# A change to a kernel

A Trainium2 kernel in raw Bass. Each change is traced through the code before it is run; then its result is given, and at the end why.

## The kernel

This version passes the check below. Parts that the changes do not touch are left out, as marked.

~~~python
from contextlib import ExitStack
import concourse.bass as bass
from concourse import mybir
ALU = mybir.AluOpType
ACT = mybir.ActivationFunctionType
AXX = mybir.AxisListType.X
F32 = mybir.dt.float32
F32R = mybir.dt.float32r
BF16 = mybir.dt.bfloat16
I32 = mybir.dt.int32
U32 = mybir.dt.uint32
ds = bass.ds
P = 128
LN_EPS = 1e-5
CAPACITY_FACTOR = 1.25
TOP_K = 2
GN = 8
GROUPS = P // GN
CPG = 3
WINDOWS = ((0, 6), (2, 8), (5, 8))
ROWS = GROUPS * CPG
STEPS = 4
SG = GROUPS // STEPS
SC = SG * CPG
SEGS = 2
ROUNDS = 4
RUNS = 8 * ROUNDS
U = 9
PARTS = ((0, 3), (3, 6), (6, 9))
RANGE = 48
def edge_columns(E):
    assert RANGE % (2 * SC) == 0
    return -(-(-(-E // P)) // RANGE) * RANGE
def padded_edges(E):
    return P * edge_columns(E) + max(P * U, edge_columns(E))
def gnn_ffn_kernel(nc, a, out, E):
    x, src, dst, pairs = a["x"], a["src"], a["dst"], a["pairs"]
    N, D = out.shape
    NX, _, F = a["W1"].shape
    T = -(-N // P)
    REST = N - (T - 1) * P
    KD, KF = D // P, F // P
    COLS = edge_columns(E)
    EDGES = P * COLS
    KEYS = GN * T
    SHIFT = 9
    THIRD = (1 << SHIFT) // CPG + 1
    assert all(r // CPG == r * THIRD >> SHIFT for r in range(ROWS))
    MID = KEYS // 2
    WIN = [(lo * T, hi * T) for lo, hi in WINDOWS]
    WIN_AT = [sum(hi - lo for lo, hi in WIN[:j]) * SG for j in range(CPG + 1)]
    HSTEPS = COLS // SC
    SEG = COLS // SEGS
    POS_BITS = SEG.bit_length()
    LOW_BITS = 6
    RSTEPS = -(-SEGS * RUNS // (2 * SC)) * 2
    NRANGE = COLS // RANGE
    BATCH = P * U
    MAXB = -(-EDGES // BATCH) + 1
    BIG = float(EDGES)
    CAP = float(-(-N * CAPACITY_FACTOR // NX))
    GT = 3
    NG = (T - 1) // GT
    CF = TOP_K * KF
    assert T % 2 == 1 and T == NG * GT + 1 and NG % 2 == 0
    assert T * P << POS_BITS < 1 << 24 and COLS % SEGS == 0 and SEG < 1 << (LOW_BITS + 8)
    assert HSTEPS % 2 == 0 and STEPS % 2 == 0 and KEYS <= 512 and MID <= 256
    assert WIN[0][0] == 0 and WIN[1][1] == WIN[2][1] == KEYS and WIN[1][0] <= WIN[0][1]
    x1_dram = nc.dram_tensor("x1_dram", (T * P, D), F32, kind="Internal").ap()
    starts_dram = nc.dram_tensor("starts_dram", (T, GROUPS), I32, kind="Internal").ap()
    h_table = nc.dram_tensor("h_table", (T * P, 2 * D), F32, kind="Internal").ap()
    with ExitStack() as ctx:
        def sb(name, shape, dt=F32):
            return ctx.enter_context(nc.sbuf_tensor(name, shape, dt))
        def sem(name):
            return ctx.enter_context(nc.semaphore(name))
        ident = sb("ident", [P, P])
        ident_r = sb("ident_r", [P, P], F32R)
        iota = sb("iota", [P, P])
        iota_src = sb("iota_src", [P, P, SC], BF16)
        iota_key = sb("iota_key", [P, KEYS, SG], BF16)
        order = sb("order", [ROWS, ROWS], BF16)
        ones = sb("ones", [P, P])
        zero = sb("zero", [P, P])
        dinv = sb("dinv", [P, T])
        eps = sb("eps", [P, 1])
# ... lines 87 to 91 left out
        W = sb("W", [P, KD, D])
# ... lines 93 to 95 left out
        before = sb("before", [T, T])
# ... lines 97 to 123 left out
        neg_mean = sb("neg_mean", [P, T])
        xsq = sb("xsq", [P, T])
# ... lines 126 to 129 left out
        rstd = sb("rstd", [P, T])
        shift = sb("shift", [P, T])
        stats = sb("stats", [P, 6])
        xin = sb("xin", [P, 2, D])
        x1 = sb("x1", [P, 2, D])
        zst = sb("zst", [P, 2, D])
# ... lines 136 to 145 left out
        WORD = 4
        TAB_AT = nc.sbuf_usable_end - (T * 2 * D + 2 * P * T) * WORD
        TAB_AT -= TAB_AT % 64
        ADJ_AT = TAB_AT + T * 2 * D * WORD
        REGION_END = ADJ_AT + 2 * P * T * WORD
        assert nc.sbuf_base <= TAB_AT, (nc.sbuf_base, TAB_AT)
        def tenants(at, end=REGION_END):
            place_at = [at]
            def take(name, shape, dt=F32):
                size = 2 if dt == BF16 else WORD
                for n in shape[1:]:
                    size *= n
                t = nc.alloc_sbuf_tensor_at(name, shape, dt, offset=place_at[0])
                place_at[0] += -(-size // 64) * 64
                assert place_at[0] <= end
                return t
            return take
        tab = tenants(TAB_AT)("tab", [P, T, 2 * D], F32R)
        room = tenants(ADJ_AT)
        adj = [room(f"adj{k}", [P, P * T], F32R) for k in range(2)]
        xs = tenants(ADJ_AT)("xs", [P, T, D])
        room = tenants(TAB_AT, ADJ_AT)
# ... lines 168 to 173 left out
        runs_i = room("runs_i", [P, SEGS, RUNS + 1], I32)
        run_pos = room("run_pos", [P, SEGS, RUNS + 1], I32)
        run_int = [room(f"run_int{i}", [P, SEGS, RUNS], I32) for i in range(6)]
        run_val = room("run_val", [P, 4, RSTEPS * SC], BF16)
        low_i = room("low_i", [P, COLS], I32)
        high_i = room("high_i", [P, COLS], I32)
        low7 = room("low7", [P, COLS], BF16)
        high = room("high", [P, COLS], BF16)
        unused = room("unused", [P, T, D], BF16)
        xn, xnT = x1, zst
        room = tenants(ADJ_AT)
        rows = room("rows", [P, U, 2 * D])
        onehot = room("onehot", [P, U, P])
        dst_gen = room("dst_gen", [P, COLS], I32)
        hit = room("hit", [P, T, NRANGE])
        cand = room("cand", [P, T, NRANGE])
        gmin, gmax, gpos = (room(n, [P, NRANGE]) for n in ("gmin", "gmax", "gpos"))
        lim = room("lim", [P, 2, T])
        span = room("span", [T, 4])
# ... lines 193 to 199 left out
        room = tenants(TAB_AT)
# ... lines 201 to 216 left out
        banks = [ctx.enter_context(nc.psum_tensor(f"bank{i}", [P, 512], F32)) for i in range(8)]
        h_ps, turn_ps, deg = banks[0:2], banks[2:4], banks[4]
        cum_ps, off_ps, flag_ps = banks[5], banks[6], banks[7]
        adj_ps, acc, zsum, rt_ps = banks[0:SG], banks[4:6], banks[6], banks[7]
        edge_ps = banks[7][:, 0:2 * ROWS]
        lim_ps = banks[0:2]
        table_ps = [banks[2][0:1, 128 * k:128 * k + T] for k in range(3)]
        zt_ps, h1_ps, y_ps = banks[0:2], banks[2:6], banks[6:8]
        held = sem("held")
        consts = sem("consts")
        x_parts = [(0, 12), (12, 24), (24, 36), (36, T)]
        x_in = [sem(f"x_in{i}") for i in range(len(x_parts))]
        edges_in = sem("edges_in")
        weights_in = sem("weights_in")
        dve_pro = sem("dve_pro")
        xstat = sem("xstat")
        sd_made = sem("sd_made")
        xn_ready = sem("xn_ready")
        xn_turned = sem("xn_turned")
        xnT_ready = sem("xnT_ready")
# ... lines 237 to 250 left out
        lo_made = sem("lo_made")
# ... lines 252 to 305 left out
        res_free = sem("res_free")
        N_CONSTS = 20 + CPG
        N_WEIGHTS = 16 * 7
        EPI = 8
        NORM = 4
        PREP = 2
        ROUTE_IX, ROUTE_W, ROUTE_WTS, ROUTE_W1, ROUTE_END = 18, 23, 24, 26, 29
        MARKS = 9
        FOUND = MARKS + SEGS * (2 * ROUNDS - 1) + 2
        DEG = FOUND + 12 + 2
        DINV = DEG + 1
        CUM = DINV + 11
        RSTD = CUM + 2
        STARTS = CUM + 1
        G_LIM, G_SPAN = 9, 15
        block = ctx.enter_context(nc.Block())
        def hold(eng, semaphore, value):
            eng.wait_ge(semaphore, value)
            eng.sem_inc(held, 1)
        def tile(buf, t):
            return buf[:, ds(t, 1), :].rearrange("p o d -> p (o d)")
        def is_dense(eng):
            eng.wait_ge(flag_ready, 1)
            return eng.value_load(flag[0:1, 0:1], min_val=0, max_val=EDGES + 4 * T * GROUPS) == 0
        def by_runs(eng):
            eng.wait_ge(runs_flag_ready, 1)
            return eng.value_load(runs_flag[0:1, 0:1], min_val=0, max_val=EDGES + P * SEGS) == 0
        def block_edges(eng, d):
            return (eng.value_load(table[0:1, 0, ds(d, 1)], min_val=0, max_val=EDGES),
                    eng.value_load(table[0:1, 1, ds(d, 1)], min_val=1, max_val=MAXB),
                    eng.value_load(table[0:1, 2, ds(d, 1)], min_val=0, max_val=MAXB * T))
        def x1_group(g, n):
            return x1_dram[ds(g * (GT * P), n * P), :].rearrange("(t p) d -> p t d", p=P)
        @block.sync
        def _(sp):
# ... lines 341 to 344 left out
            for i, (lo, hi) in enumerate(x_parts):
                sp.dma_start(xs[:, lo:hi, :], x[lo * P:hi * P, :].rearrange("(t p) d -> p t d", p=P)).then_inc(x_in[i], 16)
            sp.dma_start(W[:, :, :], a["W"].rearrange("(k p) n -> p k n", p=P)).then_inc(weights_in, 16)
            sp.dma_start(Wr[:, :, :], a["Wr"].rearrange("(k p) n -> p k n", p=P)).then_inc(weights_in, 16)
            sp.dma_start(br[:, :], a["br"].rearrange("(o n) -> o n", o=1)).then_inc(weights_in, 16)
            for buf, name in ((bias_bc, "b"), (slope_bc, "prelu_a"), (gamma_bc, "gamma"), (beta_bc, "beta")):
                sp.dma_start(buf[:, :], a[name].rearrange("(o n) -> o n", o=1).to_broadcast([P, D])).then_inc(weights_in, 16)
            sp.wait_ge(dve_pro, STARTS)
            sp.dma_start(starts_dram[:, :], starts[:, :]).then_inc(starts_out, 16)
            sp.wait_ge(starts_out, 16)
# ... lines 355 to 357 left out
                def load_edges(d, k):
                    hold(sp, raw_free, d + 1)
                    for g in range(GROUPS):
                        e = nc.s_assert_within(sp.value_load(starts_row[0:1, ds(d * GROUPS + g, 1)]), 0, EDGES,
                                               skip_runtime_bounds_check_because="counts of edges sum to at most all of them")
                        sp.dma_start(raw[g * CPG:(g + 1) * CPG, k, :, :].rearrange("j p s -> j (p s)"),
                                     pairs[ds(e, P * CPG), :].rearrange("(j p) s -> j (p s)", j=CPG)).then_inc(raw_in[k], 16)
# ... lines 365 to 368 left out
            with sp.Else():
                sp.wait_ge(lo_made, T + 2)
                sp.dma_start(dst_gen[:, :], dst[0:EDGES].rearrange("(p c) -> p c", p=P)).then_inc(g_dst_in, 16)
                sp.dma_start(h_table.rearrange("(t p) d -> p t d", p=P), tab[:, :, :].bitcast(F32)).then_inc(h_stored, 16)
                sp.wait_ge(table_ready, 1)
                with sp.Fori(0, T) as d:
                    start, n, first = block_edges(sp, d)
                    with sp.Fori(0, n) as j:
                        b = first + j
                        at = nc.s_assert_within(start + j * BATCH, 0, EDGES, skip_runtime_bounds_check_because="a block's last batch starts before its last edge")
                        def edges(t, lo, hi):
                            return t[ds(at, BATCH)].rearrange("(p u) -> p u", u=U)[:, lo:hi]
                        for h, (lo, hi) in enumerate(PARTS):
                            sp.wait_ge(slot_free, b * U + hi)
                            sp.dma_start(src_ix[h][:, :], edges(src, lo, hi)).then_inc(src_in[h], 16)
                            if h == 0:
                                sp.wait_ge(dst_free, b + 1)
# ... lines 386 to 396 left out
            def store(t, kk, n):
                sp.wait_ge(done, t * 2 + (2 * GT * 2 + 2))
                sp.dma_start(out[ds(t * P, n), :], res[0:n, kk, :]).then_inc(res_stored, 16)
                sp.wait_ge(res_stored, t * 16 + 16)
                sp.sem_inc(res_free, 1)
# ... lines 402 to 406 left out
        def _(pool):
# ... lines 408 to 431 left out
            def load_tile(d, k):
                g.dma_start(xin[:, k, :], x[ds(d * P, P), :]).then_inc(tile_in[k], 16)
            pool.sem_inc(low_biased, 1)
            pool.sem_inc(zsum_done, 2)
            g.memset(zacc[:, :], 0.0).then_inc(zacc_clear, 1)
            pool.wait_ge(zacc_clear, 1)
            def add_bias(d):
                hold(pool, low_kept, d + 3)
                pool.wait_ge(epi, d * EPI + (EPI + 1))
                g.tensor_tensor(low_b[:, :], low[:, :], bias_bc[:, :], ALU.add).then_inc(low_biased, 1)
            def store_x1(d, k):
                hold(pool, epi, d * EPI + (2 * EPI + 4))
                g.dma_start(x1_dram[ds(d * P, P), :], x1[:, k, :]).then_inc(x1_stored[k], 16)
            def finish_x1(k, stored):
                hold(pool, x1_stored[k], stored)
                pool.sem_inc(x1_out, 1)
            def add_z(d, k, n):
                hold(pool, zsum_done, d + 2)
                pool.wait_ge(epi, d * EPI + 3 * EPI)
                g.tensor_tensor(zacc[0:n, :], zacc[0:n, :], zst[0:n, k, :], ALU.add).then_inc(zsum_done, 1)
            with pool.If(is_dense(pool)):
                def ends(d, k, turn, ahead=True):
                    add_bias(d)
                    add_z(d - 1, 1 - k, P)
                    store_x1(d, k)
                    if ahead:
                        load_tile(d + 2, k)
                    finish_x1(k, turn * 16 + 16)
                load_tile(0, 0)
                load_tile(1, 1)
                add_bias(0)
                store_x1(0, 0)
                load_tile(2, 0)
                finish_x1(0, 16)
                with pool.Fori(0, T // 2 - 1) as i:
                    ends(i * 2 + 1, 1, i)
                    ends(i * 2 + 2, 0, i + 1)
                ends(T - 2, 1, T // 2 - 1, False)
                ends(T - 1, 0, T // 2, False)
                add_z(T - 1, 0, REST)
            with pool.Else():
                pool.wait_ge(lo_made, T + 2)
                for buf, pattern, m in ((gpos, [[RANGE, NRANGE]], COLS), (block_node, [[P, T]], 0), (batch_starts, [[BATCH, MAXB]], 0)):
                    g.iota(buf[:, :], pattern, base=0, channel_multiplier=m, allow_small_or_imprecise_dtypes=True).then_inc(g_consts, 1)
# ... lines 476 to 498 left out
            def bc(row, n):
                return row[:, :].rearrange("p (o d) -> p o d", o=1).to_broadcast([P, n, D])
            def prepare(gr, k, n, ahead):
                hold(pool, done, gr * (2 * GT) + 2 * GT)
                hold(pool, z_made, gr * GT + n)
                g.tensor_tensor(zb[:, k, 0:n, :], zf[:, k, 0:n, :], bc(b2w, n), ALU.add).then_inc(prep, 1)
                g.tensor_tensor(x1b[:, k, 0:n, :], x1f[:, k, 0:n, :], bc(beta_bc, n), ALU.add).then_inc(prep, 1)
                if ahead:
                    hold(pool, prep, gr * PREP + 3 * PREP)
                    g.dma_start(x1f[:, k, 0:ahead, :], x1_group(gr + 2, ahead)).then_inc(x1_in[k], 16)
            def power(t):
                hold(pool, norm, t * NORM + 3 * NORM)
                g.tensor_tensor(rstdf[:, ds(t, 1)], vare[:, ds(t, 1)], neg_half[:, :], ALU.pow).then_inc(pow_ready, 1)
# ... lines 512 to 517 left out
            def powers_and_next(gr, k, n, ahead):
                for m in range(GT):
                    power(gr * GT + m)
                prepare(gr + 2, k, n, ahead)
# ... lines 522 to 530 left out
        def _(dve):
            v = nc.vector
            pro = [0]
            def step(ins):
                pro[0] += 1
                ins.then_inc(dve_pro, 1)
            def settled():
                dve.wait_ge(dve_pro, pro[0])
            dve.sem_inc(raw_free, 2)
            dve.sem_inc(epi, 2 * EPI)
# ... lines 541 to 591 left out
            settled()
            v.tensor_copy(ident_r[:, :], ident[:, :]).then_inc(consts, 1)
            v.tensor_scalar(first_key[:, :], block_key[:, :], row_key[:, :], None, ALU.add).then_inc(decoded, 1)
            dve.wait_ge(runs_checked, 1)
            v.tensor_copy(runs_flag[:, :], flag_ps[0:1, 8:9]).then_inc(runs_flag_ready, 1)
            def one_hot(hot, numbers, values):
                n, c = hot.shape[1], hot.shape[2]
                return v.tensor_tensor(hot, numbers, values.rearrange("p (o c) -> p o c", o=1).to_broadcast([P, n, c]), ALU.is_equal)
            with dve.If(by_runs(dve)):
                def run_step(c, k):
                    cols = ds(c * SC, SC)
                    dve.wait_ge(counted, c + 1)
                    one_hot(hot_run[k][:, 2], iota_src[:, 0:T, :], run_val[:, 1, cols]).then_inc(run_hit, 1)
                    one_hot(hot_src[:, k, :, :], iota_src[:, :, :], run_val[:, 0, cols]).then_inc(ones_ready, 1)
                    dve.wait_ge(run_hit, c + 1)
                    for i in range(2):
                        v.tensor_tensor(hot_run[k][:, i], hot_run[k][:, 2],
                                        run_val[:, 2 + i, cols].rearrange("p (o c) -> p o c", o=1).to_broadcast([P, T, SC]), ALU.mult).then_inc(ones_ready, 1)
                with dve.Fori(0, RSTEPS // 2) as i:
                    run_step(i * 2, 0)
                    run_step(i * 2 + 1, 1)
            with dve.Else():
                def degree_step(c, k):
                    dve.wait_ge(counted, c + 1)
                    one_hot(hot_src[:, k, :, :], iota_src[:, :, :], low7[:, ds(c * SC, SC)]).then_inc(ones_ready, 1)
                    one_hot(hot_blk[k], iota_src[:, 0:T, :], high[:, ds(c * SC, SC)]).then_inc(ones_ready, 1)
                v.tensor_scalar(low_i[:, :], dst_all[:, 0:COLS], P - 1, None, ALU.bitwise_and).then_inc(gen_hist, 1)
                v.tensor_scalar(high_i[:, :], dst_all[:, 0:COLS], P.bit_length() - 1, None, ALU.logical_shift_right).then_inc(gen_hist, 1)
                dve.wait_ge(gen_hist, 2)
                v.tensor_copy(low7[:, :], low_i[:, :]).then_inc(gen_hist, 1)
                v.tensor_copy(high[:, :], high_i[:, :]).then_inc(gen_hist, 1)
                dve.wait_ge(gen_hist, 4)
                with dve.Fori(0, HSTEPS // 2) as i:
                    degree_step(i * 2, 0)
                    degree_step(i * 2 + 1, 1)
            dve.wait_ge(deg_ready, 1)
            step(v.tensor_copy(deg_sb[:, :], deg[:, 0:T]))
            settled()
            step(v.tensor_tensor(deg_sb[:, :], deg_sb[:, :], deg[:, T:2 * T], ALU.add))
            assert pro[0] == DEG
            dve.wait_ge(sd_made, 1)
            step(v.reciprocal(dinv[:, :], sd[:, :]))
            assert pro[0] == DINV
            dve.wait_ge(cum_made, 1)
            step(v.tensor_copy(cum[:, :], cum_ps[0:T, 0:4 * GROUPS + 1]))
# ... lines 637 to 648 left out
            assert pro[0] == STARTS
            v.tensor_copy(flag[:, :], flag_ps[0:1, 0:1]).then_inc(flag_ready, 1)
            dve.sem_inc(lo_made, 2)
            dve.wait_ge(sd_made, 2)
            step(v.reciprocal(rstd[:, :], sd1[:, :]))
            assert pro[0] == RSTD
            settled()
            def normalise(t, k):
                dve.wait_ge(xn_turned, t + 1)
                v.tensor_scalar(xn[:, k, :], tile(xs, t), neg_mean[:, ds(t, 1)], rstd[:, ds(t, 1)], ALU.add, ALU.mult).then_inc(xn_ready, 1)
            def low_part(t, k):
                dve.wait_ge(hi_made, t + 1)
                v.scalar_tensor_tensor(out=tile(tab, t)[:, D:2 * D], in0=h_ps[k][:, 0:D], scalar=dinv[:, ds(t, 1)],
                                       in1=tile(tab, t)[:, 0:D].bitcast(F32), op0=ALU.mult, op1=ALU.subtract).then_inc(lo_made, 1)
            normalise(0, 0)
            normalise(1, 1)
            with dve.Fori(0, T // 2 - 1) as i:
                for k in range(2):
                    normalise(i * 2 + (k + 2), k)
                    low_part(i * 2 + k, k)
            normalise(T - 1, 0)
            for t in range(T - 3, T):
                low_part(t, t % 2)
            dve.wait_ge(lo_made, T + 2)
            dve.wait_ge(weights_in, N_WEIGHTS)
            def x1_sum(d, k, alone):
                e = d * EPI + 2 * EPI
                dve.wait_ge(epi, e)
                dve.wait_ge(acc_ready, d + 1)
                dve.wait_ge(low_biased, d + 2)
                v.scalar_tensor_tensor(out=agg[:, :], in0=acc[k][:, 0:D], scalar=dinv[:, ds(d, 1)], in1=low_b[:, :],
                                       op0=ALU.mult, op1=ALU.add).then_inc(epi, 1)
                dve.wait_ge(epi, e + 1)
                v.scalar_tensor_tensor(out=neg[:, :], in0=agg[:, :], scalar=0.0, in1=slope_bc[:, :], op0=ALU.min, op1=ALU.mult).then_inc(epi, 1)
                dve.wait_ge(epi, e + 2)
                v.scalar_tensor_tensor(out=agg[:, :], in0=agg[:, :], scalar=0.0, in1=neg[:, :], op0=ALU.max, op1=ALU.add).then_inc(epi, 1)
            def x1_stats(d, k, alone, loaded):
                e = d * EPI + 2 * EPI
                dve.wait_ge(epi, e + 3)
                dve.wait_ge(tile_in[k], loaded)
                dve.wait_ge(x1_out, d + (1 + alone))
                v.tensor_tensor(x1[:, k, :], xin[:, k, :], agg[:, :], ALU.add).then_inc(epi, 1)
                hold(dve, epi, e + 4)
                v.bn_stats(stats[:, :], x1[:, k, :]).then_inc(epi, 1)
                hold(dve, epi, e + 5)
                v.bn_aggr(mvb[:, :], stats[:, :]).then_inc(epi, 1)
            def x1_norm(d, k, alone):
                e = d * EPI + 2 * EPI
                hold(dve, sd2_made, d * 2 + 2)
                v.reciprocal(rstd[:, ds(d, 1)], sd[:, 0:1]).then_inc(epi, 1)
                dve.wait_ge(epi, e + 7)
                dve.wait_ge(zsum_done, d + (1 + alone))
                v.tensor_scalar(zst[:, k, :], x1[:, k, :], mvb[:, 0:1], rstd[:, ds(d, 1)], ALU.subtract, ALU.mult).then_inc(epi, 1)
            with dve.If(is_dense(dve)):
                def decode(b, k, loaded):
                    source, target = raw[:, k, :, 0], raw[:, k, :, 1]
                    dve.wait_ge(raw_in[k], loaded)
                    v.tensor_scalar(blk_i[:, :], source, P.bit_length() - 1, None, ALU.logical_shift_right).then_inc(decoded, 1)
                    dve.wait_ge(decoded, b * 4 + 2)
                    dve.wait_ge(edges_turned, b + 1)
                    v.scalar_tensor_tensor(out=place_row[:, :], in0=blk_i[:, :], scalar=float(-P), in1=source, op0=ALU.mult, op1=ALU.add).then_inc(decoded, 1)
                    v.scalar_tensor_tensor(out=wide[:, :], in0=target, scalar=float(T), in1=blk_i[:, :], op0=ALU.mult, op1=ALU.add).then_inc(decoded, 1)
                    dve.wait_ge(decoded, b * 4 + 4)
                    dve.sem_inc(raw_free, 1)
                    v.tensor_scalar(key_row[:, :], wide[:, :], first_key[:, ds(b, 1)], float(MID), ALU.add, ALU.min).then_inc(decoded, 1)
                def hot_step(b, k, s):
                    kk = s % 2
                    if s == 0:
                        dve.wait_ge(turned_kept, b + 1)
                    dve.wait_ge(bank_ready, b * (STEPS * SG) + (s + 1) * SG)
                    v.tensor_tensor(hot_src[:, kk, :, :].rearrange("p n (j c) -> p n j c", j=CPG), iota_src[:, :, :].rearrange("p n (j c) -> p n j c", j=CPG),
                                    turned[:, k, 0, :].rearrange("p (o j g) -> p o j g", o=1, j=CPG)[:, :, :, s * SG:(s + 1) * SG].to_broadcast([P, P, CPG, SG]),
                                    ALU.is_equal).then_inc(hot_ready, 1)
                    for j, (lo, hi) in enumerate(WIN):
                        at = j * GROUPS + s * SG
                        one_hot(hot_win[kk][j], iota_key[:, lo:hi, :], turned[:, k, 1, at:at + SG]).then_inc(hot_ready, 1)
                def rows_of(b, k, turn, ends, following=True):
                    hot_step(b, k, 0)
# ... lines 727 to 737 left out
                PER = 16 * GROUPS
# ... lines 739 to 752 left out
            with dve.Else():
                gs = [0]
                def gstep(ins):
                    gs[0] += 1
                    ins.then_inc(g_pro, 1)
                def gsettled():
                    dve.wait_ge(g_pro, gs[0])
                shape = [P, T, NRANGE]
                def over_blocks(r):
                    return r[:, :].rearrange("p (o g) -> p o g", o=1).to_broadcast(shape)
# ... lines 763 to 798 left out
                with dve.Fori(0, T) as d:
                    _, n, first = block_edges(dve, d)
                    with dve.Fori(0, n) as j:
# ... lines 802 to 807 left out
                        for u in range(U):
                            dve.wait_ge(slot_free, b * U + (u + 1))
                            v.tensor_scalar(onehot[:, u, :], iota[:, :], dst_loc[:, u:u + 1], None, ALU.is_equal).then_inc(onehot_ready, 1)
                    x1_sum(d, 0, 1)
                    x1_stats(d, 0, 1, d * 16 + 16)
                    x1_norm(d, 0, 1)
            dve.wait_ge(epi, (T + 2) * EPI)
            v.scalar_tensor_tensor(out=shift[:, :], in0=mean[:, :], scalar=-1.0, in1=rstd[:, :], op0=ALU.mult, op1=ALU.mult).then_inc(shift_ready, 1)
            rs = [0]
            def rstep(ins):
                rs[0] += 1
                ins.then_inc(rt, 1)
            def rsettled():
                dve.wait_ge(rt, rs[0])
            def row(i, n=NX):
                return route[0:1, i, 0:n]
            def softmax(out_row, in_row, n, acts):
                rstep(v.tensor_reduce(row(8, 1), in_row, AXX, ALU.max))
                rsettled()
                rstep(v.tensor_scalar(row(9, n), in_row, row(8, 1), None, ALU.subtract))
                dve.wait_ge(rt_act, acts)
                rstep(v.tensor_reduce(row(8, 1), row(10, n), AXX, ALU.add))
                rsettled()
                rstep(v.reciprocal(row(8, 1), row(8, 1)))
                rsettled()
                rstep(v.tensor_scalar(out_row, row(10, n), row(8, 1), None, ALU.mult))
                rsettled()
# ... lines 835 to 858 left out
            def split_z(g, k, n):
                for q in range(KD):
                    dve.wait_ge(zh_kept, g * KD + (KD + q + 1))
                    v.tensor_tensor(zTl[:, k, q, 0:n], zt_ps[q][:, 0:n], zTh[:, k, q, 0:n].bitcast(F32), ALU.subtract).then_inc(zl_kept, 1)
            def split_g(g, k, n):
                for c in range(CF):
                    dve.wait_ge(g_made, g * (2 * CF) + (2 * c + 10))
                    v.tensor_tensor(gl[:, k, c, 0:n], gf[:, c % 2, 0:n], gh[:, k, c, 0:n].bitcast(F32), ALU.subtract).then_inc(gl_made, 1)
            def out_stats(g, k, m):
# ... lines 868 to 871 left out
                dve.wait_ge(done, t * 2 + (2 * GT + 2))
                v.tensor_tensor(pre[:, m, :], y_ps[(k * GT + m) % 2][:, 0:D], zb[:, k, m, :], ALU.add).then_inc(norm, 1)
                hold(dve, norm, e + 1)
                v.bn_stats(stf[:, m, :], pre[:, m, :]).then_inc(norm, 1)
                hold(dve, norm, e + 2)
                v.bn_aggr(mvf[:, m, :], stf[:, m, :]).then_inc(norm, 1)
                dve.wait_ge(norm, e + 3)
                v.tensor_scalar(vare[:, ds(t, 1)], mvf[:, m, 1:2], LN_EPS, None, ALU.add).then_inc(norm, 1)
            def out_end(g, k, m):
                t = g * GT + m
                v.scalar_tensor_tensor(out=pre[:, m, :], in0=pre[:, m, :], scalar=mvf[:, m, 0:1], in1=gamma_bc[:, :],
                                       op0=ALU.subtract, op1=ALU.mult).then_inc(done, 1)
                dve.wait_ge(pow_ready, t + 1)
                dve.wait_ge(done, t * 2 + (4 * GT + 1))
                dve.wait_ge(prep, g * PREP + (2 * PREP + 2))
                dve.wait_ge(res_free, t + 1)
                v.scalar_tensor_tensor(out=res[:, (k * GT + m) % 2, :], in0=pre[:, m, :], scalar=rstdf[:, ds(t, 1)], in1=x1b[:, k, m, :],
                                       op0=ALU.mult, op1=ALU.add).then_inc(done, 1)
            def output(g, k, n):
                out_stats(g, k, 0)
                for m in range(1, n):
                    out_stats(g, k, m)
                    out_end(g, k, m - 1)
                out_end(g, k, n - 1)
# ... lines 896 to 921 left out
        def _(act):
# ... lines 923 to 925 left out
            act.sem_inc(zh_kept, KD)
            act.sem_inc(g_made, 8)
            act.wait_ge(consts, N_CONSTS)
            xs_done = [0]
            def xstep(ins):
                xs_done[0] += 1
                ins.then_inc(xstat, 1)
            def xsettled():
                act.wait_ge(xstat, xs_done[0])
            for i, (lo, hi) in enumerate(x_parts):
                act.wait_ge(x_in[i], 16)
                for t in range(lo, hi):
                    xstep(s.activation(unused[:, t, :], xs[:, t, :], ACT.Copy, accum_out=xsum[:, t:t + 1]))
                xsettled()
                xstep(s.activation(neg_mean[:, lo:hi], xsum[:, lo:hi], ACT.Copy, scale=-1.0 / D))
                xsettled()
                for t in range(lo, hi):
                    xstep(s.activation(unused[:, t, :], xs[:, t, :], ACT.Square, bias=neg_mean[:, t:t + 1], accum_out=xsq[:, t:t + 1]))
            xsettled()
            act.wait_ge(dve_pro, DEG)
            s.activation(sd[:, :], deg_sb[:, :], ACT.Sqrt, bias=ones[:, 0:1]).then_inc(sd_made, 1)
            s.activation(sd1[:, :], xsq[:, :], ACT.Sqrt, scale=1.0 / D, bias=eps[:, :]).then_inc(sd_made, 1)
            act.wait_ge(dve_pro, DINV)
            def keep_xnT(t, k):
                act.wait_ge(xn_turned, t + 3)
                s.copy(xnT[:, k, :], turn_ps[k][:, 0:D]).then_inc(xnT_ready, 1)
            def keep_h(t, k):
                act.wait_ge(h_made, t + 1)
                s.activation(tile(tab, t)[:, 0:D], h_ps[k][:, 0:D], ACT.Copy, scale=dinv[:, ds(t, 1)]).then_inc(hi_made, 1)
            keep_xnT(0, 0)
            with act.Fori(0, T // 2) as i:
                for k in range(2):
                    keep_xnT(i * 2 + (k + 1), 1 - k)
                    keep_h(i * 2 + k, k)
            keep_h(T - 1, 0)
            act.wait_ge(lo_made, T + 2)
            def keep_low(d, k):
                act.wait_ge(acc_ready, d + 1)
                act.wait_ge(low_biased, d + 1)
                s.activation(low[:, :], acc[k][:, D:2 * D], ACT.Copy, scale=dinv[:, ds(d, 1)]).then_inc(low_kept, 1)
            def deviation(d):
                act.wait_ge(epi, d * EPI + (2 * EPI + 6))
                s.copy(mean[:, ds(d, 1)], mvb[:, 0:1]).then_inc(sd2_made, 1)
                s.activation(sd[:, 0:1], mvb[:, 1:2], ACT.Sqrt, bias=eps[:, :]).then_inc(sd2_made, 1)
            with act.If(is_dense(act)):
                def keep_edges(b, k):
                    act.wait_ge(edges_turned, b + 2)
                    s.copy(turned[:, k, :, :].rearrange("p v r -> p (v r)"), edge_ps).then_inc(turned_kept, 1)
                def keep_counts(b, k, s_):
                    for j in range(SG):
                        act.wait_ge(bank_ready, b * (STEPS * SG) + (s_ * SG + j + 1 + 2 * SG))
                        at = (s_ * SG + j) * KEYS
                        s.copy(adj[k][:, at:at + KEYS], adj_ps[j][:, 0:KEYS]).then_inc(bank_kept, 1)
                def counts(b, k, ends, following=True):
                    if ends > 1:
                        deviation(b - 3)
                    if ends:
                        keep_low(b - 2, k)
                    for s_ in range(STEPS):
                        keep_counts(b, k, s_)
                        if s_ == 1 and following:
                            keep_edges(b + 1, 1 - k)
# ... lines 988 to 1007 left out
            def normalise_again(g, k, n, loaded):
                act.wait_ge(x1_in[k], loaded)
                act.wait_ge(z_turned, g + 1)
                act.wait_ge(prep, g * PREP + PREP)
                for m in range(n):
                    t = g * GT + m
                    s.activation(zf[:, k, m, :], x1f[:, k, m, :], ACT.Identity, scale=rstd[:, ds(t, 1)], bias=shift[:, ds(t, 1)]).then_inc(z_made, 1)
            def keep_z(g, k, n):
                act.wait_ge(z_turned, g + 3)
                for q in range(KD):
                    s.copy(zTh[:, k, q, 0:n], zt_ps[q][:, 0:n]).then_inc(zh_kept, 1)
            def gelus(g, k, n, tiles):
                for c in tiles:
                    if c == 0:
                        act.wait_ge(y_made, g * GT + GT)
                    act.wait_ge(h1_made, g * CF + (c + 1))
                    bias = b1e[:, c // KF, c % KF:c % KF + 1]
                    s.activation(gh[:, k, c, 0:n], h1_ps[c % 4][:, 0:n], ACT.Gelu, bias=bias).then_inc(g_made, 1)
                    act.wait_ge(gl_made, g * CF + (c + 1))
                    s.activation(gf[:, c % 2, 0:n], h1_ps[c % 4][:, 0:n], ACT.Gelu, bias=bias).then_inc(g_made, 1)
# ... lines 1028 to 1049 left out
                    keep_z(i * 2 + (k + 2), k, GT * P)
            gelus(NG - 1, 1, GT * P, range(half))
            normalise_again(NG, 0, 1, (NG // 2 + 1) * 16)
            gelus(NG - 1, 1, GT * P, range(half, CF))
            keep_z(NG, 0, P)
            gelus(NG, 0, P, range(CF))
        @block.tensor
        def _(pe):
            mm = nc.tensor.matmul
            pe.sem_inc(xn_turned, 2)
            pe.sem_inc(counted, 2)
            pe.sem_inc(bank_ready, 2 * SG)
            pe.sem_inc(slot_free, U)
            pe.sem_inc(edges_turned, 1)
            pe.sem_inc(z_turned, 2)
            pe.sem_inc(y_made, 2 * GT)
            pe.wait_ge(consts, N_CONSTS + 1)
            pe.wait_ge(dve_pro, FOUND)
            for i, col in enumerate([unsorted[:, :]] + [overfull[:, i:i + 1] for i in range(SEGS)]):
                last = mm(flag_ps[0:1, 8:9], col, ones[:, 0:1], start=(i == 0), stop=(i == SEGS))
# ... lines 1070 to 1072 left out
                def count_runs(c, k):
                    pe.wait_ge(ones_ready, c * 3 + 3)
                    rows_ = hot_run[k].rearrange("p v n c -> p (v n) c")
                    for q in range(SC):
                        last = mm(deg[:, 0:2 * T], hot_src[:, k, :, q], rows_[:, 0:2 * T, q], start=False, stop=True, skip_group_check=True)
                    last.then_inc(counted, 1)
# ... lines 1079 to 1083 left out
                def count(c, k):
                    pe.wait_ge(ones_ready, c * 2 + 2)
                    for q in range(SC):
                        last = mm(deg[:, 0:T], hot_src[:, k, :, q], hot_blk[k][:, :, q], start=False, stop=True, skip_group_check=True)
                    last.then_inc(counted, 1)
# ... lines 1089 to 1091 left out
                pe.wait_ge(counted, HSTEPS + 2)
            pe.sem_inc(deg_ready, 1)
            pe.wait_ge(dve_pro, DEG)
            mm(cum_ps[0:T, 0:4 * GROUPS + 1], deg_sb[:, :], below[:, :], start=True, stop=True).then_inc(cum_made, 1)
            pe.wait_ge(dve_pro, CUM)
            mm(flag_ps[0:1, 0:1], unsorted[:, :], ones[:, 0:1], start=True, stop=False)
            for i in range(4):
                mm(flag_ps[0:1, 0:1], lost[:, i:i + 1], ones[0:T, 0:1], start=False, stop=(i == 3))
            mm(off_ps[0:T, 0:GROUPS], before[:, :], total[:, :], start=True, stop=True).then_inc(off_made, 1)
            def turn_x(t, k):
                pe.wait_ge(xn_ready, t + 1)
                for q in range(KD):
                    last = nc.tensor.transpose(turn_ps[k][:, q * P:(q + 1) * P], xn[:, k, q * P:(q + 1) * P], ident[:, :])
                last.then_inc(xn_turned, 1)
            def make_h(t, k):
                pe.wait_ge(xnT_ready, t + 1)
                pe.wait_ge(lo_made, t + 1)
                for q in range(KD):
                    last = mm(h_ps[k][:, 0:D], xnT[:, k, q * P:(q + 1) * P], W[:, q, :], start=(q == 0), stop=(q == KD - 1))
                last.then_inc(h_made, 1)
            pe.wait_ge(weights_in, N_WEIGHTS)
            turn_x(0, 0)
            with pe.Fori(0, T // 2) as i:
                for k in range(2):
                    turn_x(i * 2 + (k + 1), 1 - k)
                    make_h(i * 2 + k, k)
            make_h(T - 1, 0)
            def add_loop(d, k):
                pe.wait_ge(low_kept, d + 1)
                pe.wait_ge(epi, d * EPI + 1)
                return mm(acc[k][:, :], ident_r[:, :], tile(tab, d), start=True, stop=True)
            pe.wait_ge(lo_made, T + 2)
            pe.wait_ge(flag_ready, 1)
            with pe.If(is_dense(pe)):
                def turn_edges(b, first=False):
                    pe.wait_ge(decoded, b * 4 + 5)
                    if not first:
                        pe.wait_ge(turned_kept, b)
                    for i, row in enumerate((place_row, key_row)):
                        last = mm(edge_ps[:, i * ROWS:(i + 1) * ROWS], row[:, :], order[:, :], start=True, stop=True)
                    last.then_inc(edges_turned, 1)
                def count_edges(b, s):
                    kk = s % 2
                    pe.wait_ge(hot_ready, b * ((1 + CPG) * STEPS) + (1 + CPG) * (s + 1))
                    for g in range(SG):
                        pe.wait_ge(bank_kept, b * (STEPS * SG) + (s * SG + g + 1))
                        for j, (lo, hi) in enumerate(WIN):
                            last = mm(adj_ps[g][:, lo:hi], hot_src[:, kk, :, j * SG + g], hot_win[kk][j][:, :, g],
                                      start=(j == 0), stop=True, skip_group_check=True)
                        last.then_inc(bank_ready, 1)
                def add_rows(k, lo, hi):
                    nodes = adj[k][:, :].rearrange("p (n q) -> p n q", q=T)
                    for q in range(lo, hi):
                        last = mm(acc[k][:, :], nodes[:, :, q], tab[:, q, :], start=False, stop=True, skip_group_check=True)
                    if hi == T:
                        last.then_inc(acc_ready, 1)
                cuts = [T * s // STEPS for s in range(STEPS + 1)]
                def window(d, k, following, after):
                    for s in range(STEPS):
                        if following:
                            count_edges(d + 1, s)
                        if s == 1 and after:
                            turn_edges(d + 2)
                        if s == 0:
                            pe.wait_ge(bank_kept, d * (STEPS * SG) + (STEPS * SG + SG))
                            add_loop(d, k)
                        add_rows(k, cuts[s], cuts[s + 1])
# ... lines 1159 to 1200 left out
            def turn_z(g, k, n):
                pe.wait_ge(z_made, g * GT + n)
                pe.wait_ge(zh_kept, g * KD + KD)
                pe.wait_ge(zl_kept, g * KD + KD)
                for m in range(n):
                    for q in range(KD):
                        last = nc.tensor.transpose(zt_ps[q][:, m * P:(m + 1) * P], zf[:, k, m, q * P:(q + 1) * P], ident[:, :])
                last.then_inc(z_turned, 1)
            def hidden(g, k, n):
                pe.wait_ge(zl_kept, g * KD + 2 * KD)
                for e in range(TOP_K):
                    for f in range(KF):
                        c = e * KF + f
                        pe.wait_ge(g_made, g * (2 * CF) + (2 * c + 2))
                        terms = [(w, z, q) for q in range(KD) for w, z in ((W1h, zTh), (W1h, zTl), (W1l, zTh))]
                        for i, (w, z, q) in enumerate(terms):
                            last = mm(h1_ps[c % 4][:, 0:n], w[:, e, q, f * P:(f + 1) * P], z[:, k, q, 0:n],
                                      start=(i == 0), stop=(i == len(terms) - 1))
                        last.then_inc(h1_made, 1)
            def output(g, k, n):
                pe.wait_ge(rt, ROUTE_END)
                pe.wait_ge(gl_made, g * CF + (CF + 2))
                for m in range(n):
                    pe.wait_ge(norm, (g * GT + m) * NORM + 1)
                    terms = [(x_, w, c) for c in range(CF) for x_, w in ((gh, W2h), (gh, W2l), (gl, W2h))]
                    for i, (x_, w, c) in enumerate(terms):
                        last = mm(y_ps[(k * GT + m) % 2][:, 0:D], x_[:, k, c, m * P:(m + 1) * P], w[:, c // KF, c % KF, :],
                                  start=(i == 0), stop=(i == len(terms) - 1))
                    last.then_inc(y_made, 1)
# ... lines 1230 to 1246 left out
INPUTS = {"x": "x", "src": "src", "dst": "dst", "L0_gnn_W": "W", "L0_gnn_b": "b", "L0_gnn_prelu_a": "prelu_a",
          "L0_ffn_Wr": "Wr", "L0_ffn_br": "br", "L0_ffn_W1": "W1", "L0_ffn_b1": "b1", "L0_ffn_W2": "W2",
          "L0_ffn_b2": "b2", "L0_ffn_gamma": "gamma", "L0_ffn_beta": "beta"}
def kernel(**inputs):
# ... lines 1251 to 1268 left out
    for short, v in laid_out.items():
        arrays[f"in_{short}"] = v
        args[short] = nc.dram_tensor(f"in_{short}", v.shape, mybir.dt.from_np(v.dtype), kind="ExternalInput").ap()
    out = nc.dram_tensor("out_0", inputs["x"].shape, F32, kind="ExternalOutput").ap()
# ... lines 1273 to 1276 left out
~~~

## The check

Each version is built for the chip and then run in the instruction-level simulator with its race detector on. The run must end, and the outputs must be finite and agree with the reference within bounds. A version can fail by a data race, a semaphore race, a deadlock, NaN or inf, wrong values, a read of memory that it has not written, or a refusal by the build. The simulator fills memory that was never written with NaN and refuses most reads of bytes that still belong to an earlier tile.

## Change 1, to the kernel above

~~~diff
--- before.py
+++ after.py
@@ -62,7 +62,7 @@
     GT = 3
     NG = (T - 1) // GT
     CF = TOP_K * KF
-    assert T % 2 == 1 and T == NG * GT + 1 and NG % 2 == 0
+    assert T % 4 == 1 and T == NG * GT + 1 and NG % 2 == 0
     assert T * P << POS_BITS < 1 << 24 and COLS % SEGS == 0 and SEG < 1 << (LOW_BITS + 8)
     assert HSTEPS % 2 == 0 and STEPS % 2 == 0 and KEYS <= 512 and MID <= 256
     assert WIN[0][0] == 0 and WIN[1][1] == WIN[2][1] == KEYS and WIN[1][0] <= WIN[0][1]
@@ -74,6 +74,7 @@
             return ctx.enter_context(nc.sbuf_tensor(name, shape, dt))
         def sem(name):
             return ctx.enter_context(nc.semaphore(name))
+        x_parts = [(0, 12), (12, 24), (24, 36), (36, T)]
         ident = sb("ident", [P, P])
         ident_r = sb("ident_r", [P, P], F32R)
         iota = sb("iota", [P, P])
@@ -180,7 +181,10 @@
         low7 = room("low7", [P, COLS], BF16)
         high = room("high", [P, COLS], BF16)
         unused = room("unused", [P, T, D], BF16)
-        xn, xnT = x1, zst
+        xstats = room("xstats", [P, x_parts[-1][1] - x_parts[-1][0], 6])
+        xmv = room("xmv", [P, x_parts[-1][1] - x_parts[-1][0], 2])
+        xn = [x1[:, 0, :], x1[:, 1, :], xin[:, 0, :], xin[:, 1, :]]
+        xnT = zst
         room = tenants(ADJ_AT)
         rows = room("rows", [P, U, 2 * D])
         onehot = room("onehot", [P, U, P])
@@ -224,7 +228,6 @@
         zt_ps, h1_ps, y_ps = banks[0:2], banks[2:6], banks[6:8]
         held = sem("held")
         consts = sem("consts")
-        x_parts = [(0, 12), (12, 24), (24, 36), (36, T)]
         x_in = [sem(f"x_in{i}") for i in range(len(x_parts))]
         edges_in = sem("edges_in")
         weights_in = sem("weights_in")
@@ -312,7 +315,8 @@
         ROUTE_IX, ROUTE_W, ROUTE_WTS, ROUTE_W1, ROUTE_END = 18, 23, 24, 26, 29
         MARKS = 9
         FOUND = MARKS + SEGS * (2 * ROUNDS - 1) + 2
-        DEG = FOUND + 12 + 2
+        XSTAT = FOUND + 12 + 2 * (x_parts[-1][1] - x_parts[-1][0]) + 2
+        DEG = XSTAT + 2
         DINV = DEG + 1
         CUM = DINV + 11
         RSTD = CUM + 2
@@ -457,6 +461,7 @@
                     if ahead:
                         load_tile(d + 2, k)
                     finish_x1(k, turn * 16 + 16)
+                pool.wait_ge(lo_made, T + 2)
                 load_tile(0, 0)
                 load_tile(1, 1)
                 add_bias(0)
@@ -624,6 +629,17 @@
                 with dve.Fori(0, HSTEPS // 2) as i:
                     degree_step(i * 2, 0)
                     degree_step(i * 2 + 1, 1)
+            lo, hi = x_parts[-1]
+            dve.wait_ge(x_in[-1], 16)
+            for t in range(lo, hi):
+                step(v.bn_stats(xstats[:, t - lo, :], xs[:, t, :]))
+            settled()
+            for t in range(lo, hi):
+                step(v.bn_aggr(xmv[:, t - lo, :], xstats[:, t - lo, :]))
+            settled()
+            step(v.tensor_scalar(neg_mean[:, lo:hi], xmv[:, :, 0], -1.0, None, ALU.mult))
+            step(v.tensor_scalar(xsq[:, lo:hi], xmv[:, :, 1], float(D), None, ALU.mult))
+            assert pro[0] == XSTAT
             dve.wait_ge(deg_ready, 1)
             step(v.tensor_copy(deg_sb[:, :], deg[:, 0:T]))
             settled()
@@ -655,19 +671,19 @@
             settled()
             def normalise(t, k):
                 dve.wait_ge(xn_turned, t + 1)
-                v.tensor_scalar(xn[:, k, :], tile(xs, t), neg_mean[:, ds(t, 1)], rstd[:, ds(t, 1)], ALU.add, ALU.mult).then_inc(xn_ready, 1)
+                v.tensor_scalar(xn[k], tile(xs, t), neg_mean[:, ds(t, 1)], rstd[:, ds(t, 1)], ALU.add, ALU.mult).then_inc(xn_ready, 1)
             def low_part(t, k):
                 dve.wait_ge(hi_made, t + 1)
                 v.scalar_tensor_tensor(out=tile(tab, t)[:, D:2 * D], in0=h_ps[k][:, 0:D], scalar=dinv[:, ds(t, 1)],
                                        in1=tile(tab, t)[:, 0:D].bitcast(F32), op0=ALU.mult, op1=ALU.subtract).then_inc(lo_made, 1)
-            normalise(0, 0)
-            normalise(1, 1)
-            with dve.Fori(0, T // 2 - 1) as i:
-                for k in range(2):
-                    normalise(i * 2 + (k + 2), k)
-                    low_part(i * 2 + k, k)
+            for t in range(4):
+                normalise(t, t)
+            with dve.Fori(0, T // 4 - 1) as i:
+                for m in range(4):
+                    normalise(i * 4 + (m + 4), m)
+                    low_part(i * 4 + m, m % 2)
             normalise(T - 1, 0)
-            for t in range(T - 3, T):
+            for t in range(T - 5, T):
                 low_part(t, t % 2)
             dve.wait_ge(lo_made, T + 2)
             dve.wait_ge(weights_in, N_WEIGHTS)
@@ -932,7 +948,7 @@
                 ins.then_inc(xstat, 1)
             def xsettled():
                 act.wait_ge(xstat, xs_done[0])
-            for i, (lo, hi) in enumerate(x_parts):
+            for i, (lo, hi) in enumerate(x_parts[:-1]):
                 act.wait_ge(x_in[i], 16)
                 for t in range(lo, hi):
                     xstep(s.activation(unused[:, t, :], xs[:, t, :], ACT.Copy, accum_out=xsum[:, t:t + 1]))
@@ -944,19 +960,20 @@
             xsettled()
             act.wait_ge(dve_pro, DEG)
             s.activation(sd[:, :], deg_sb[:, :], ACT.Sqrt, bias=ones[:, 0:1]).then_inc(sd_made, 1)
+            act.wait_ge(dve_pro, XSTAT)
             s.activation(sd1[:, :], xsq[:, :], ACT.Sqrt, scale=1.0 / D, bias=eps[:, :]).then_inc(sd_made, 1)
             act.wait_ge(dve_pro, DINV)
             def keep_xnT(t, k):
-                act.wait_ge(xn_turned, t + 3)
+                act.wait_ge(xn_turned, t + 5)
                 s.copy(xnT[:, k, :], turn_ps[k][:, 0:D]).then_inc(xnT_ready, 1)
             def keep_h(t, k):
                 act.wait_ge(h_made, t + 1)
                 s.activation(tile(tab, t)[:, 0:D], h_ps[k][:, 0:D], ACT.Copy, scale=dinv[:, ds(t, 1)]).then_inc(hi_made, 1)
             keep_xnT(0, 0)
-            with act.Fori(0, T // 2) as i:
-                for k in range(2):
-                    keep_xnT(i * 2 + (k + 1), 1 - k)
-                    keep_h(i * 2 + k, k)
+            with act.Fori(0, T // 4) as i:
+                for m in range(4):
+                    keep_xnT(i * 4 + (m + 1), (m + 1) % 2)
+                    keep_h(i * 4 + m, m % 2)
             keep_h(T - 1, 0)
             act.wait_ge(lo_made, T + 2)
             def keep_low(d, k):
@@ -1056,7 +1073,7 @@
         @block.tensor
         def _(pe):
             mm = nc.tensor.matmul
-            pe.sem_inc(xn_turned, 2)
+            pe.sem_inc(xn_turned, 4)
             pe.sem_inc(counted, 2)
             pe.sem_inc(bank_ready, 2 * SG)
             pe.sem_inc(slot_free, U)
@@ -1098,10 +1115,10 @@
             for i in range(4):
                 mm(flag_ps[0:1, 0:1], lost[:, i:i + 1], ones[0:T, 0:1], start=False, stop=(i == 3))
             mm(off_ps[0:T, 0:GROUPS], before[:, :], total[:, :], start=True, stop=True).then_inc(off_made, 1)
-            def turn_x(t, k):
+            def turn_x(t, m):
                 pe.wait_ge(xn_ready, t + 1)
                 for q in range(KD):
-                    last = nc.tensor.transpose(turn_ps[k][:, q * P:(q + 1) * P], xn[:, k, q * P:(q + 1) * P], ident[:, :])
+                    last = nc.tensor.transpose(turn_ps[m % 2][:, q * P:(q + 1) * P], xn[m][:, q * P:(q + 1) * P], ident[:, :])
                 last.then_inc(xn_turned, 1)
             def make_h(t, k):
                 pe.wait_ge(xnT_ready, t + 1)
@@ -1111,10 +1128,10 @@
                 last.then_inc(h_made, 1)
             pe.wait_ge(weights_in, N_WEIGHTS)
             turn_x(0, 0)
-            with pe.Fori(0, T // 2) as i:
-                for k in range(2):
-                    turn_x(i * 2 + (k + 1), 1 - k)
-                    make_h(i * 2 + k, k)
+            with pe.Fori(0, T // 4) as i:
+                for m in range(4):
+                    turn_x(i * 4 + (m + 1), (m + 1) % 4)
+                    make_h(i * 4 + m, m % 2)
             make_h(T - 1, 0)
             def add_loop(d, k):
                 pe.wait_ge(low_kept, d + 1)
~~~

### Trace

1. Hunks in order.
- The assert becomes `T % 4 == 1`.
- `x_parts` moves up, beside `sb`.
- `xstats`, `xmv` join the room `tenants(TAB_AT, ADJ_AT)`; `xn` becomes four slots, two in `x1` and two in `xin`.
- `XSTAT` is inserted and `DEG` is based on it.
- The dense Pool branch gains `pool.wait_ge(lo_made, T + 2)` before `load_tile(0, 0)`.
- DVE gains bn_stats/bn_aggr over the last x part, writing `neg_mean` and `xsq` columns; its normalise loop goes by four.
- ACT drops the last part, gains a wait on `XSTAT`, and changes `keep_xnT` to `t + 5` with loops of four.
- PE seeds `xn_turned` with 4 and unrolls by four; `turn_x` takes a slot m.

2. Is the new assert met? `T % 2 == 1`, `T == NG * GT + 1` and even NG give T = 6m + 1; `KEYS <= 512` gives T <= 64, and `(36, T)` needs T > 36. The candidates are 37, 43, 49, 55, 61, of which 37, 49, 61 satisfy the new assert. N is not printed. Parts of 12, 12, 12 suggest 13 for the last, hence T = 49. That value is used below; it is an inference, not a certainty.

3. Space. With T = 49 and 13 tiles, `xstats` takes 312 bytes, rounded to 320, and `xmv` 104, rounded to 128: 448 bytes per partition. `acc[k]` is one bank of 512 columns holding 2D, so D = 256 fits, and the room is 49 * 512 * 4 = 100352 bytes. `unused` takes 25088 of it. The total depends on COLS and omitted tenants, and the growth is small.

4. New DVE statistics. `dve.wait_ge(x_in[-1], 16)` orders the one DMA of tiles 36..48 before the reads, and 16 is its full count, as the Trainium skill on DMA requires. The thirteen bn_stats write separate rows; `settled()` then precedes thirteen bn_aggr, and another precedes the two tensor_scalar. Same-engine read-after-write is therefore waited on, which the Trainium skill on VectorE demands. The operands are SBUF fp32, `xmv[:, :, 0]` has step 2 inside dim 1, and the partitions stay in dim 0.

5. Count. The old `FOUND + 12` steps come first, then 13 + 13 + 2 = 28 = `2 * 13 + 2`, so `assert pro[0] == XSTAT` agrees. Two degree steps follow and match `DEG = XSTAT + 2`. The branch bodies between use other semaphores. DINV, CUM and RSTD shift along with DEG, and PE's and ACT's waits use those names.

6. Values. The ACT path leaves in `xsq` the sum of (x - mean)^2, and `scale=1.0 / D` makes it a variance. DVE writes variance times `float(D)`, the same quantity; `neg_mean` is -mean in both. ACT writes columns 0..35 and DVE 36..48, which are disjoint bytes.

7. Who orders DVE's `xsq` before ACT's `sd1`? ACT first passes `act.wait_ge(dve_pro, DEG)`, and DEG exceeds XSTAT, so the later wait is redundant. In the other direction DVE's normalise reads ACT's `neg_mean` after `dve.wait_ge(sd_made, 2)`, and ACT issued `sd1` only after `xsettled()`. Both halves are ordered.

8. Could the tab region be overwritten while `xstats` is live? The first tab write is ACT's `keep_h`, behind `act.wait_ge(dve_pro, DINV)`, which exceeds XSTAT. `unused` is a different range of the room. That question is closed by the DINV wait. Reuse of xs by `adj` and `dst_gen` comes after `lo_made` T + 2; DVE's own wait on `x_in[-1]` and its normalise precede that value.

9. Four-slot pipeline, first trips. `xn_turned` starts at 4. normalise(0..3) wait for 1..4 and pass. normalise(4, 0) waits for 5, that is turn_x(0) complete, the last reader of slot 0. PE does turn_x(0, 0), turn_x(1, 1), make_h(0, 0). ACT's `keep_xnT(0)` waits for 5 = 4 + 1, correct.

10. Does turn_x(t + 2) overwrite `turn_ps[t % 2]` while ACT reads? PE issues make_h(t) in between, and it waits `xnT_ready, t + 1`, which is the copy of t complete. Does `keep_xnT(t + 2)` overwrite `xnT` under make_h(t)? ACT runs `keep_h(t)` first, which waits `h_made, t + 1`. The `h_ps` reuse is guarded by `pe.wait_ge(lo_made, t + 1)`: with the seed of 2 that means low_part(t - 2), itself after `hi_made`. So the deeper `xn` has not removed any of these guards.

11. Middle trip, i = 5. DVE does normalise(24, 0), low_part(20, 0), then (25, 1), (21, 1), (26, 2), (22, 0), (27, 3), (23, 1). normalise(24) needs 25, so turn_x(20). PE's turn_x(20) follows make_h(18), needing lo_made 19, low_part(16); that was issued in the previous trip. low_part(20) needs make_h(20), which follows turn_x(21) and needs low_part(18); all precede it. No cycle.

12. Last trip. The DVE Fori has 49 // 4 - 1 = 11 trips: normalise up to 47, low_part up to 43; then normalise(48, 0) and low_part 44..48. The PE and ACT loops have 12 trips: turn_x and keep_xnT up to 48, make_h and keep_h up to 47, with 48 in the tail. turn_x(48) uses slot (3 + 1) % 4 = 0, where normalise(48, 0) wrote. `h_ps` parity is t % 2 everywhere. lo_made ends at 49 + 2 = T + 2.

13. `xin` is the riskiest memory: Pool's load DMA now overwrites transpose sources. In the dense branch the added wait precedes `load_tile(0, 0)`. lo_made = T + 2 follows low_part(48), then hi_made, make_h(48), keep_xnT(48) and its wait on turn_x(48), so every transpose has finished. The other branch opens with the same wait. DVE's own `xin` writes lie on that chain too.

14. Can the Pool wait hang? Before lo_made reaches T + 2, DVE, ACT and PE wait on SP's input loads (edges, x, weights), consts and each other; on these three engines the Pool work now delayed (`load_tile`, `add_bias`, `store_x1`) feeds only waits issued after their own `lo_made` waits, such as `tile_in` and `low_biased`. No printed cycle arises.

15. Names and forms: `xn[m][:, q * P:(q + 1) * P]` slices an AP again, as `tile(tab, t)[:, 0:D]` does. `x1`, `xin` and `x_parts` are defined before use. The semaphore seeds keep one incrementing engine each.

16. Weighing: no printed line shows a fault. The riskiest new access is the Pool DMA into `xin`, closed by `pool.wait_ge(lo_made, T + 2)`. The residual risks are an unseen T and the room total, both ending in a build refusal. The forecast is a pass.

Verdict before the run: it passes the check (chance of passing: 88 in 100).

### Result

The version passed the check.

## Why change 1 passed

A near version failed with a data race:

~~~text
RaceCondition: Single-core race (core 0)
WRITE(xin) without proper synchronization with prior op WRITE(xin) which is DVE instruction #112, but this WRITE is only synchronized with DVE instructions through #108. The current op is SDMA packets on SWDGE queue 0 (qPoolDynamic) engines 0,1,2,3,4,5,6,7,8,9,10,11,12,13,14,15 (#0 on engine 0).
[cut]
~~~

From that version to this one:

~~~diff
--- before.py
+++ after.py
@@ -462,4 +462,5 @@
                         load_tile(d + 2, k)
                     finish_x1(k, turn * 16 + 16)
+                pool.wait_ge(lo_made, T + 2)
                 load_tile(0, 0)
                 load_tile(1, 1)
~~~

The change makes both slots of `xin` into transpose sources: `xn = [x1[:, 0, :], x1[:, 1, :], xin[:, 0, :], xin[:, 1, :]]`. DVE's `normalise` writes them and PE's `turn_x` reads them. Pool's `load_tile` writes the same slots by DMA.

In the near version the last printed wait of Pool on DVE before the dense branch's `load_tile(0, 0)` is the one on `flag_ready`, inside `is_dense`. DVE raises `flag_ready` before it issues any `normalise`. The message fits: the SWDGE write to `xin` is ordered with DVE only through #108, while #112 writes `xin`. Likely #108 is the `flag` copy and #112 is `normalise(2, 2)`; the message names neither.

`pool.wait_ge(lo_made, T + 2)` closes this. With the seed of 2, that value means the last `low_part` is complete. It waited on `hi_made`, hence on the last `make_h`, on `xnT_ready`, and on `keep_xnT`'s wait for every `turn_x`. So both DVE's writes and PE's reads of `xin` are finished. The Else branch already opened with this wait.

Before the change `xn` was `x1` alone, so an early load into `xin` met no other user. The deciding rule comes from the code and the message: the DMA needs a wait that covers the last writer and reader. A chip run of either version is not run.

The trace in hindsight. The forecast was right. Step 13 decided it: it picked the Pool DMA into `xin` as the riskiest access and followed `lo_made` back to the last transpose. The near version's race confirms that this line is needed.

Recounted at T = 49: the new DVE steps are 13 + 13 + 2 = 28, the DVE loop has 11 trips, the PE and ACT loops 12, and `lo_made` ends at 51.

Step 2's T = 49 was a guess from 37, 49 and 61. Steps 3 and 5 rested partly on left-out lines, the room's other tenants and the earlier counted steps. The result settles that the new assert holds, the room fits and the `XSTAT` and `DEG` counts agree, but not which T was used.

To carry over. When a pipeline borrows a buffer that another engine later fills by DMA, check that in each branch the first fill waits for the last borrowed write and read, not merely for a flag raised before the borrowing starts.
